# Gate routing pipeline deepened by one group: pick, routing, ranking, placement and row scatter shifted across the tensor, scalar, vector and Pool streams, with the tail schedule rearranged

A Trainium2 kernel in raw Bass, reviewed for correctness before it was run.

## The reference

~~~python
import numpy as np
import jax
import jax.numpy as jnp
def _softmax(x, axis=-1):
    return jax.nn.softmax(x, axis=axis)
def _gelu(x):
    return jax.nn.gelu(x, approximate=True)
def _silu(x):
    return jax.nn.silu(x)
def _sigmoid(x):
    return jax.nn.sigmoid(x)
def _layernorm(x, axis=-1, eps=1e-05):
    m = jnp.mean(x, axis=axis, keepdims=True)
    v = jnp.var(x, axis=axis, keepdims=True)
    return (x - m) / jnp.sqrt(v + eps)
def _scatter_add(tgt, idx, src, axis=0):
    return tgt.at[idx].add(src)
def _segment_sum(src, seg, n):
    return jax.ops.segment_sum(src, seg, n)
kernel_name = 'mk_adj_ffn_d1_adj_r2_c386f8'
def setup_inputs(seed: int=0):
    np.random.seed(seed)
    _w = jnp.asarray
    def _rec_inputs():
        import jax
        import jax.numpy as jnp
        _gk = jax.random.key(seed)
        x = -0.0002928 + 1 * jax.random.normal(jax.random.fold_in(_gk, 1), (64, 128, 128), jnp.float32)
        _a = jax.random.bernoulli(jax.random.fold_in(_gk, 2), 0.015625, (64, 128, 128))
        _a = jnp.logical_or(_a, jnp.swapaxes(_a, -1, -2))
        _a = jnp.logical_or(_a, jnp.eye(128, dtype=bool))
        adj = _a.astype(jnp.int32)
        return (x, adj)
    x, adj = _rec_inputs()
    def _L0_gnn_setup():
        import jax, jax.numpy as jnp
        import numpy as np
        OUT = 128
        NUM_LAYERS = 3
        def _gru_cell(inp, h, w_ih, w_hh, b_ih, b_hh):
            gi = inp @ w_ih.T + b_ih
            gh = h @ w_hh.T + b_hh
            i_r, i_z, i_n = jnp.split(gi, 3, axis=-1)
            h_r, h_z, h_n = jnp.split(gh, 3, axis=-1)
            r = jax.nn.sigmoid(i_r + h_r)
            z = jax.nn.sigmoid(i_z + h_z)
            n = jnp.tanh(i_n + r * h_n)
            return (1.0 - z) * n + z * h
        key = jax.random.key(seed)
        ks = jax.random.split(key, 8)
        B, N, D = (32, 256, 128)
        x = jax.random.normal(ks[0], (B, N, D), dtype=jnp.float32)
        adj = jax.random.randint(ks[1], (B, N, N), 0, 2, dtype=jnp.int32)
        s = 1.0 / np.sqrt(OUT)
        weight = jax.random.uniform(ks[2], (NUM_LAYERS, OUT, OUT), jnp.float32, -s, s)
        w_ih = jax.random.uniform(ks[3], (3 * OUT, OUT), jnp.float32, -s, s)
        w_hh = jax.random.uniform(ks[4], (3 * OUT, OUT), jnp.float32, -s, s)
        b_ih = jax.random.uniform(ks[5], (3 * OUT,), jnp.float32, -s, s)
        b_hh = jax.random.uniform(ks[6], (3 * OUT,), jnp.float32, -s, s)
        return {'x': x, 'adj': adj, 'weight': weight, 'w_ih': w_ih, 'w_hh': w_hh, 'b_ih': b_ih, 'b_hh': b_hh}
    _L0_gnn_all = _L0_gnn_setup()
    _L0_gnn_in = {k: v for k, v in _L0_gnn_all.items() if k in ('weight', 'w_ih', 'w_hh', 'b_ih', 'b_hh')}
    del _L0_gnn_all
    def _L0_ffn_setup():
        import jax, jax.numpy as jnp
        import numpy as np
        C = 128
        HID = 512
        E = 8
        TEMP = 1.0
        key = jax.random.key(seed)
        ks = jax.random.split(key, 7)
        x = jax.random.normal(ks[0], (8, 8192, C), dtype=jnp.float32)
        W1 = jax.random.normal(ks[1], (C, HID), dtype=jnp.float32) * 0.02
        b1 = jnp.zeros((HID,), dtype=jnp.float32)
        Wg = jax.random.normal(ks[2], (HID, E), dtype=jnp.float32) * 0.02
        bg = jnp.zeros((E,), dtype=jnp.float32)
        Wd = jax.random.normal(ks[3], (E, HID, C), dtype=jnp.float32) * 0.02
        bd = jnp.zeros((E, C), dtype=jnp.float32)
        return {'x': x, 'W1': W1, 'b1': b1, 'Wg': Wg, 'bg': bg, 'Wd': Wd, 'bd': bd}
    _L0_ffn_all = _L0_ffn_setup()
    _L0_ffn_in = {k: v for k, v in _L0_ffn_all.items() if k in ('W1', 'b1', 'Wg', 'bg', 'Wd', 'bd')}
    del _L0_ffn_all
    return {'x': x, 'adj': adj, 'L0_gnn_weight': _L0_gnn_in['weight'], 'L0_gnn_w_ih': _L0_gnn_in['w_ih'], 'L0_gnn_w_hh': _L0_gnn_in['w_hh'], 'L0_gnn_b_ih': _L0_gnn_in['b_ih'], 'L0_gnn_b_hh': _L0_gnn_in['b_hh'], 'L0_ffn_W1': _L0_ffn_in['W1'], 'L0_ffn_b1': _L0_ffn_in['b1'], 'L0_ffn_Wg': _L0_ffn_in['Wg'], 'L0_ffn_bg': _L0_ffn_in['bg'], 'L0_ffn_Wd': _L0_ffn_in['Wd'], 'L0_ffn_bd': _L0_ffn_in['bd']}
def reference(x, adj, L0_gnn_weight, L0_gnn_w_ih, L0_gnn_w_hh, L0_gnn_b_ih, L0_gnn_b_hh, L0_ffn_W1, L0_ffn_b1, L0_ffn_Wg, L0_ffn_bg, L0_ffn_Wd, L0_ffn_bd):
    import jax
    import jax.numpy as jnp
    def _L0_gnn_ref(x, adj, weight, w_ih, w_hh, b_ih, b_hh):
        import jax, jax.numpy as jnp
        import numpy as np
        OUT = 128
        NUM_LAYERS = 3
        def _gru_cell(inp, h, w_ih, w_hh, b_ih, b_hh):
            gi = inp @ w_ih.T + b_ih
            gh = h @ w_hh.T + b_hh
            i_r, i_z, i_n = jnp.split(gi, 3, axis=-1)
            h_r, h_z, h_n = jnp.split(gh, 3, axis=-1)
            r = jax.nn.sigmoid(i_r + h_r)
            z = jax.nn.sigmoid(i_z + h_z)
            n = jnp.tanh(i_n + r * h_n)
            return (1.0 - z) * n + z * h
        A = (adj != 0).astype(x.dtype)
        h = x
        L = weight.shape[0]
        for i in range(L):
            m = jnp.einsum('bnd,de->bne', h, weight[i])
            aggr = jnp.einsum('bst,bsd->btd', A, m)
            h = _gru_cell(aggr, h, w_ih, w_hh, b_ih, b_hh)
        return h
    def _L0_ffn_ref(x, W1, b1, Wg, bg, Wd, bd):
        import jax, jax.numpy as jnp
        import numpy as np
        C = 128
        HID = 512
        E = 8
        TEMP = 1.0
        orig_shape = x.shape
        xf = x.reshape(-1, orig_shape[-1])
        H = jax.nn.gelu(xf @ W1 + b1, approximate=False)
        probs = jax.nn.softmax((H @ Wg + bg) / TEMP, axis=-1)
        assign = jnp.argmax(probs, axis=-1)
        out = jnp.zeros_like(xf)
        for e in range(Wd.shape[0]):
            y = H @ Wd[e] + bd[e]
            sel = (assign == e)[:, None]
            out = out + jnp.where(sel, probs[:, e:e + 1] * y, 0.0)
        return out.reshape(orig_shape)
    x = x + _L0_gnn_ref(_layernorm(x, axis=-1), adj, L0_gnn_weight, L0_gnn_w_ih, L0_gnn_w_hh, L0_gnn_b_ih, L0_gnn_b_hh)
    x = x + _L0_ffn_ref(_layernorm(x, axis=-1), L0_ffn_W1, L0_ffn_b1, L0_ffn_Wg, L0_ffn_bg, L0_ffn_Wd, L0_ffn_bd)
    return x
_drawn_inputs = setup_inputs
def setup_inputs(seed=0):
    import zlib
    import numpy as np
    out = dict(_drawn_inputs(seed))
    spreads = {'L0_ffn_b1': (0.0, 0.8), 'L0_ffn_bg': (0.0, 0.5), 'L0_ffn_bd': (0.0, 0.681)}
    factors = {'L0_ffn_W1': 5.896, 'L0_ffn_Wg': 5.659, 'L0_ffn_Wd': 7.728}
    for name, (base, spread) in spreads.items():
        noise = np.random.default_rng([zlib.crc32(name.encode()), seed]).standard_normal(out[name].shape)
        drawn = base * np.exp(spread * noise) if base else spread * noise
        out[name] = jnp.asarray(drawn.astype(out[name].dtype))
    for name, factor in factors.items():
        out[name] = (out[name] * factor).astype(out[name].dtype)
    return out
~~~

## The kernel before

This version passed the check below.

Parts that the change does not touch are left out, as marked.

~~~python
import concourse.bass as bass
from concourse import mybir
from contextlib import ExitStack
fp32 = mybir.dt.float32
f32r = mybir.dt.float32r
bf16 = mybir.dt.bfloat16
i32 = mybir.dt.int32
u32 = mybir.dt.uint32
ALU = mybir.AluOpType
ACT = mybir.ActivationFunctionType
AX = mybir.AxisListType
P = 128
GR = 4
NT = GR * P
LAYERS = 3
QUAD = 4
UNITS = QUAD * LAYERS
def build(nc, x, adj, W, w_ih, w_hh, b_ih, b_hh, W1, b1, Wg, bg, Wd, bd, out):
    GRAPHS = x.shape[0]
    GROUPS = GRAPHS // GR
    QUADS = GROUPS // QUAD
    TOK = GRAPHS * P
    HID = W1.shape[1]
    KC = HID // P
    CT = P // KC
    E = Wd.shape[0]
    EPS = 1e-5
    REGION = TOK + P
    ROW = P + 4
    MEAN, RSTD, PROB, TOKEN = P, P + 1, P + 2, P + 3
    SLOTS = (TOK + E * (P - 1)) // P
    SGROUPS = -(-SLOTS // GR)
    FINE = SGROUPS - 3
    RING = 6
    NOBODY = 1 << 20
    EARLY = 9
    EARLY_SG = (EARLY * GR - E + 1) // GR
    EARLY_SLOTS = EARLY_SG * GR
    LATE_SLOTS = SLOTS - EARLY_SLOTS
    h_out = out.rearrange("a n c -> (a n) c")
    sorted_rows = nc.dram_tensor("sorted_rows", ((E + 1) * REGION, ROW), fp32).ap()
    ctx = ExitStack()
    with ctx:
        def sb(name, shape, dt=fp32):
            return ctx.enter_context(nc.sbuf_tensor(name, shape, dt))
        def sem(name):
            return ctx.enter_context(nc.semaphore(name))
# ... lines 48 to 67 left out
        A = sb("A", [P, QUAD, NT], f32r)
# ... lines 69 to 109 left out
        HT = adj_f[:, 0:2 * KC * NT].rearrange("p (b k n) -> p b k n", b=2, k=KC)
# ... lines 111 to 115 left out
        bank = [ctx.enter_context(nc.psum_tensor(f"bank{i}", [P, NT], fp32)) for i in range(8)]
# ... lines 117 to 154 left out
        UN = UNITS * QUADS
        KINDS = {"all": (0, 1, 2), "first": (0,), "later": (1, 2), "inner": (0, 1), "last": (2,)}
# ... lines 157 to 170 left out
        STATS, SCALE, NORMAL, SPLIT, EDGES = range(5)
        EARLY_STATS = GROUPS - QUAD
        GATE_STATS = 3 + UNITS
        def before_gate(g):
            return GATE_STATS + (g // QUAD) * UNITS + (g % QUAD) * 2
        FFN_WEIGHTS = UN - 9
        def landed(n, ways):
            return (n // ways + 1) * (GR * 16)
        def inside(s, n):
            return 0 <= s < n
        FFN_LOADS = 16 * 6
# ... lines 182 to 189 left out
        def _(sp):
# ... lines 191 to 204 left out
            sp.dma_start(wg_sb[:, :, 0:E], Wg.rearrange("(k p) e -> p k e", p=P)).then_inc(ffn_in, 16)
            sp.dma_start(b1c[:], b1.rearrange("(k p) -> p k", p=P), allow_slow_non_contiguous=True).then_inc(ffn_in, 16)
            sp.dma_start(bd_bc[:], bd.rearrange("e c -> (e c)").partition_broadcast(P)).then_inc(ffn_in, 16)
            sp.dma_start(bg_col[0:E, :], bg.rearrange("(e o) -> e o", o=1)).then_inc(ffn_in, 16)
# ... lines 209 to 218 left out
            sp.wait_ge(tab_ok, 1)
            sp.wait_ge(g_early, EARLY * GR * 16)
            for sg in range(RING):
                load_rows(sg)
# ... lines 223 to 228 left out
            sp.wait_ge(tab_ok, 2)
            sp.wait_ge(g_late, (GROUPS - EARLY) * GR * 16)
            sp.wait_ge(pad_ok, (E + 1) * 16)
            for sg in range(EARLY_SG, SGROUPS):
# ... lines 233 to 236 left out
        def _(pool):
# ... lines 238 to 292 left out
                if s in (2 * UNITS, 3 * UNITS, 4 * UNITS):
                    row_scales(s // UNITS - 2)
            def row_scales(batch):
                var = xrow[:, batch * QUAD * GR:(batch + 1) * QUAD * GR, RSTD]
                pool.wait_ge(g_mv, (batch + 1) * QUAD)
                nc.gpsimd.tensor_scalar(var, var, EPS, None, ALU.add).then_inc(g_nw, 1)
                pool.wait_ge(g_nw, batch + 1)
                nc.gpsimd.tensor_tensor(var, var, half[:], ALU.pow).then_inc(g_rstd, 1)
            def gate_step(s):
                g = s - 3
                if s == 3:
                    row_scales(QUADS - 1)
                if inside(g, GROUPS):
                    if g == 0:
                        pool.wait_ge(g_tok, 1)
                    pool.wait_ge(g_prob, g + 1)
                    pool.wait_ge(g_pos, g + 1)
                    settle(pool)
                    for j in range(GR):
                        nc.gpsimd.indirect_dma_start(
                            out=sorted_rows, out_offset=bass.IndirectOffsetOnAxis(ap=pos[:, g, j:j + 1], axis=0),
                            in_=xrow[:, g * GR + j, :], in_offset=None).then_inc(g_early if g < EARLY else g_late, 16)
            def step(s):
                if inside(s - 1, SGROUPS):
                    b = (s - 1) % 2
                    pool.wait_ge(e_home, s)
                    for j in range(slots(s - 1)):
                        pool.wait_ge(e_yo, (s - 1) * GR + j + 1)
                        settle(pool)
                        nc.gpsimd.indirect_dma_start(
                            out=h_out, out_offset=bass.IndirectOffsetOnAxis(
                                ap=home[:, s - 1, j:j + 1], axis=0),
                            in_=yo[:, b, j, :], in_offset=None, bounds_check=TOK - 1, oob_is_err=False).then_inc(e_out[b], 16)
            for s in range(-3, UN + 1):
                step_gnn(s)
            for s in range(3, GROUPS + 3):
                gate_step(s)
            for s in range(1, SGROUPS + 1):
                step(s)
        @block.tensor
        def _(pe):
            def three(o, w_hi, w_lo, x_hi, x_lo, start, stop):
                nc.tensor.matmul(o, w_hi, x_hi, start=start, stop=False)
                nc.tensor.matmul(o, w_hi, x_lo, start=False, stop=False)
                return nc.tensor.matmul(o, w_lo, x_hi, start=False, stop=stop)
            pe.wait_ge(c_id, 2)
            pe.wait_ge(w_in, 48)
            for k, o in ((0, pR), (1, pZ), (2, pGH)):
                for j in range(3):
                    last = nc.tensor.transpose(o[:, j * P:(j + 1) * P], wraw[:, 3 * k + j, :], ident[:])
                last.then_inc(wt_ps, 1)
            pe.wait_ge(wt_sb, 2)
            for l, o in enumerate((pGI, pAG, pF)):
                nc.tensor.matmul(o[:, 0:3 * P], wT[:, 3 + l, :], wT[:, 0:3, :].rearrange("p g e -> p (g e)"),
                                 start=True, stop=True).then_inc(wf_ps, 1)
            def step_gnn(s):
                g, b = s % QUAD, s % 2
                if exists(s):
# ... lines 351 to 356 left out
                    for k, (o, freed) in enumerate(((pR, r_ok), (pZ, z_ok), (pGH, rhn_ok))):
                        hold(pe, freed, made("all", s - 1))
                        w = slice(k * P, (k + 1) * P)
                        last = three(o[:], whh_hi[:, w], whh_lo[:, w], hT_hi[:, g, :], hT_lo[:, g, :],
                                     start=True, stop=(k == 2))
                    last.then_inc(hh_ps, 1)
                u = s - 3
                if exists(u) and layer(u) == LAYERS - 1:
                    hold(pe, h_ok, made("all", u))
                    hold(pe, x1_ok, made("last", u - 1))
                    for j in range(GR):
                        last = nc.tensor.transpose(pF[:, j * P:(j + 1) * P], hT[:, u % QUAD, j * P:(j + 1) * P], ident[:])
                    last.then_inc(f_ps, 1)
                u = s + 1
# ... lines 371 to 383 left out
                if exists(s):
                    hold(pe, aghi_ok, made("all", s))
                    hold(pe, aglo_ok, made("all", s))
                    for k, (o, done) in enumerate(((pR, r_ps), (pZ, z_ps), (pGI, in_ps))):
# ... lines 388 to 390 left out
                        three(o[:], wf_hi[:, layer(s), w], wf_lo[:, layer(s), w], ag_hi[:, b, :], ag_lo[:, b, :],
                              start=(k == 2), stop=True).then_inc(done, 1)
                if exists(u):
                    if s == -1:
# ... lines 395 to 403 left out
                    for j in range(GR):
                        c = slice(j * P, (j + 1) * P)
                        nc.tensor.matmul(pAG[:, c], hn_hi[:, u % 2, c], A[:, u % QUAD, c], start=True, stop=False)
                        last = nc.tensor.matmul(pAG[:, c], hn_lo[:, u % 2, c], A[:, u % QUAD, c], start=False, stop=True)
                    last.then_inc(ag_ps, 1)
            def turned(g):
                pe.wait_ge(g_xn, g + 1)
                hold(pe, g_xlo, g)
                for j in range(GR):
                    last = nc.tensor.transpose(pT[:, j * P:(j + 1) * P], xn[:, g % 4, j * P:(j + 1) * P], ident[:])
                last.then_inc(g_t, 1)
            HB = (pR, pZ, pGH, pGI)
            def hidden(xb, chunks, done, n=NT):
                for k in chunks:
                    w = slice(k * P, (k + 1) * P)
                    three(HB[k][:, 0:n], w1_hi[:, w], w1_lo[:, w], hT_hi[:, xb, 0:n], hT_lo[:, xb, 0:n],
                          start=True, stop=True).then_inc(done, 1)
            def gate_step(s):
                if inside(s + 1, GROUPS):
                    turned(s + 1)
                if inside(s, GROUPS):
                    if s == 0:
                        pe.wait_ge(w1_hi_done, 1)
                        pe.wait_ge(w1_lo_done, 1)
                        for read in (r_ok, z_ok, rhn_ok, cand_ok):
                            pe.wait_ge(read, UN)
                    pe.wait_ge(g_xhi, s + 1)
                    pe.wait_ge(g_xlo, s + 1)
                    hold(pe, g_h, s * KC - 2)
                    hidden(s % 2, (0, 1), g_w1)
                if inside(s - 1, GROUPS):
                    if s == 1:
                        pe.wait_ge(ffn_in, FFN_LOADS)
                    pe.wait_ge(g_h, s * KC)
                    hold(pe, g_lgT, s - 1)
                    for k in range(KC):
                        last = nc.tensor.matmul(pAG[k * CT:(k + 1) * CT, :], wg_sb[:, k, :], HT[:, (s - 1) % 2, k, :],
                                                start=True, stop=True, tile_position=(0, k * CT))
                    last.then_inc(g_lg, 1)
                if inside(s, GROUPS):
                    hold(pe, g_h, s * KC)
                    hidden(s % 2, (2, 3), g_w1)
                if inside(s - 1, GROUPS):
                    if s == 1:
                        pe.wait_ge(c_dv, 2)
                    pe.wait_ge(g_lgT, s)
                    hold(pe, g_sh, s - 1)
                    for j in range(GR):
                        last = nc.tensor.matmul(pX[:, j * E:(j + 1) * E], lgT[:, j * P:(j + 1) * P], pick[:], start=True, stop=True)
                    last.then_inc(g_pick, 1)
                if inside(s - 2, GROUPS):
                    b = (s - 2) % 2
                    if s == 2:
                        pe.wait_ge(c_msk, 3)
                        pe.wait_ge(x1_ok, GROUPS)
                    pe.wait_ge(g_oh, s - 1)
                    hold(pe, g_pos, s - 2)
                    nc.tensor.matmul(pF[:, 0:(GR + 1) * E], before[:], oh[:, b, :, :].rearrange("p g e -> p (g e)"),
                                     start=True, stop=False)
                    for j in range(1, GR + 1):
                        last = nc.tensor.matmul(pF[:, j * E:(GR + 1) * E], ones[:],
                                                oh[:, b, 0:GR + 1 - j, :].rearrange("p g e -> p (g e)"),
                                                start=False, stop=(j == GR))
                    last.then_inc(g_rk, 1)
            def table(n):
                pe.wait_ge(t_made, n * 3)
                for k in range(3):
                    last = nc.tensor.matmul(pX[0:1, (k + 1) * P:(k + 2) * P], tab[:, k:k + 1], ident[:],
                                            start=True, stop=True)
                last.then_inc(tab_ps, 1)
            def rows_ready(sg):
# ... lines 475 to 477 left out
            def turned_rows(sg):
                pe.wait_ge(e_xn, sg * GR + slots(sg))
                for j in range(slots(sg)):
                    last = nc.tensor.transpose(pT[:, j * P:(j + 1) * P], xn[:, sg % 2, j * P:(j + 1) * P], ident[:])
                last.then_inc(e_t, 1)
            def expert(sg, j, o):
                at = pe.value_load(wd_tab[0:1, sg * GR + j:sg * GR + j + 1], min_val=0, max_val=(E - 1) * KC * P)
                for k in range(KC):
                    last = nc.tensor.matmul(o, HT[:, sg % 2, k, j * P:(j + 1) * P], wd_sb[:, bass.ds(at + k * P, P)],
                                            start=(k == 0), stop=(k == KC - 1))
                return last
# ... lines 489 to 492 left out
            YB = (pF, pX, pAG)
            def step(s):
                if inside(s, SGROUPS):
                    rows_ready(s)
                    if s == 0:
                        pe.wait_ge(g_h, GROUPS * KC)
                    hidden(s % 2, range(KC), e_w1)
                if inside(s + 1, SGROUPS):
                    turned_rows(s + 1)
                if inside(s - 1, SGROUPS):
                    o = (pAG, pF)[(s - 1) % 2]
                    if s - 1 == 0:
                        pe.wait_ge(tab_ok, 1)
                    if s - 1 == 1:
                        pe.wait_ge(g_pos, GROUPS)
                    if s - 1 == EARLY_SG:
                        pe.wait_ge(tab_ok, 2)
# ... lines 510 to 518 left out
            def last_rows():
                one, two = SGROUPS - 2, SGROUPS - 1
                rows_ready(two)
                slot_alone(one, 0)
# ... lines 523 to 527 left out
                slot_alone(one, 3)
                pe.wait_ge(e_h, SGROUPS * KC)
                for j in range(slots(two)):
                    slot_alone(two, j)
            for s in range(-3, UN):
                step_gnn(s)
            for s in range(3):
                step_gnn(UN + s)
                gate_step(s)
            for s in range(3, EARLY + 4):
                gate_step(s)
            table(1)
            for s in range(EARLY + 4, GROUPS):
                gate_step(s)
            step(-1)
            gate_step(GROUPS)
            step(0)
            step(1)
            gate_step(GROUPS + 1)
            step(2)
            table(2)
            for s in range(3, SGROUPS - 1):
                step(s)
            last_rows()
        @block.scalar
        def _(act):
            act.dma_start(bi[:], b_ih.rearrange("(k p) -> p k", p=P), allow_slow_non_contiguous=True).then_inc(b_in, 16)
            act.dma_start(bh[:], b_hh.rearrange("(k p) -> p k", p=P), allow_slow_non_contiguous=True).then_inc(b_in, 16)
            act.wait_ge(wt_ps, 1)
            nc.scalar.activation(wT[:, 0:3, :].rearrange("p g e -> p (g e)"), pR[:, 0:3 * P], ACT.Copy).then_inc(wt_sb, 1)
            act.wait_ge(wt_ps, 3)
            nc.scalar.activation(wT[:, 3:6, :].rearrange("p g e -> p (g e)"), pGH[:, 0:3 * P], ACT.Copy).then_inc(wt_sb, 1)
            nc.scalar.activation(whh_hi[:], pZ[:, 0:3 * P], ACT.Copy).then_inc(whi_done, 1)
            for l, o in enumerate((pGI, pAG, pF)):
                act.wait_ge(wf_ps, l + 1)
                nc.scalar.activation(wf_hi[:, l, :], o[:, 0:3 * P], ACT.Copy).then_inc(whi_done, 1)
            act.wait_ge(c_dv, 1)
            def new_state(u):
                hold(act, cand_ok, made("all", u))
                nc.scalar.activation(n_sb[:, u % 2, :], cand[:, u % 2, :], ACT.Tanh, bias=bi[:, 2:3]).then_inc(n_ok, 1)
            def normalise(u):
                act.wait_ge(shift_ok, 2 * (made("first", u) - QUAD))
                for j in range(GR):
                    last = nc.scalar.activation(xn[:, u % QUAD, j * P:(j + 1) * P], xres[:, graph0(u) + j, :], ACT.Identity,
                                                bias=shift_by[:, u % QUAD, j:j + 1], scale=mv[:, u % QUAD, j, 1:2])
                last.then_inc(xn_ok, 1)
            def rows_high(u):
                hold(act, xn_ok, made("first", u))
                nc.scalar.activation(hn_hi[:, u % 2, :], xn[:, u % QUAD, :], ACT.Copy).then_inc(x0hi_ok, 1)
            def step_gnn(s):
                b, u = s % 2, s + 1
                if exists(s):
                    hold(act, ag_ps, made("all", s))
                    nc.scalar.activation(ag_hi[:, b, :], pAG[:], ACT.Copy).then_inc(aghi_ok, 1)
                if exists(s - 1):
# ... lines 583 to 595 left out
                if exists(s):
                    hold(act, r_ps, made("all", s))
                    nc.scalar.activation(r_sb[:, b, :], pR[:], ACT.Sigmoid, bias=bsum[:, 0:1]).then_inc(r_ok, 1)
                    hold(act, z_ps, made("all", s))
                    nc.scalar.activation(z_sb[:, s % QUAD, :], pZ[:], ACT.Sigmoid, bias=bsum[:, 1:2]).then_inc(z_ok, 1)
                if first(u):
                    act.wait_ge(h0lo_ok, made("first", u))
                    nc.scalar.activation(hT[:, u % QUAD, :], pT[:], ACT.Copy).then_inc(h0_ok, 1)
                u = s - 2
                if exists(u) and layer(u) < LAYERS - 1:
                    hold(act, h_ok, made("all", u))
                    nc.scalar.activation(hT_hi[:, u % QUAD, :], hT[:, u % QUAD, :], ACT.Copy).then_inc(hthi_ok, 1)
                if s >= 3 and first(s + ahead(s)[SPLIT]):
                    rows_high(s + ahead(s)[SPLIT])
                if s == FFN_WEIGHTS:
                    act.wait_ge(ffn_in, FFN_LOADS)
                    nc.scalar.activation(w1_hi[:], w1raw[:], ACT.Copy).then_inc(w1_hi_done, 1)
            def turned_high(g):
                act.wait_ge(g_t, g + 1)
                nc.scalar.activation(hT_hi[:, g % 2, :], pT[:], ACT.Copy).then_inc(g_xhi, 1)
            def gelus(hb, s, chunks, ready, done, n=NT):
                for k in chunks:
                    hold(act, ready, s * KC + k + 1)
                    nc.scalar.activation(HT[:, hb, k, 0:n], HB[k][:, 0:n], ACT.Gelu, bias=b1c[:, k:k + 1]).then_inc(done, 1)
            HB = (pR, pZ, pGH, pGI)
            def gate_step(s):
                if s > 0 and inside(s + 1, GROUPS):
                    turned_high(s + 1)
                if inside(s, GROUPS):
                    hold(act, g_lg, s - 1)
                    gelus(s % 2, s, (0, 1), g_w1, g_h)
                if s == 0:
                    turned_high(1)
                    new_state(UN - 1)
                if inside(s - 1, GROUPS):
                    act.wait_ge(g_lg, s)
                    hold(act, g_pick, s - 1)
                    nc.scalar.activation(lgT[:], pAG[:], ACT.Identity, bias=bg_col[:, 0:1]).then_inc(g_lgT, 1)
                if inside(s - 2, GROUPS):
                    b = (s - 2) % 2
                    act.wait_ge(g_sh, s - 1)
                    hold(act, g_prob, s - 3)
                    nc.scalar.activation(th[:, b, :, :], sh[:, b, :, :], ACT.Tanh, scale=0.5).then_inc(g_th, 1)
                if inside(s, GROUPS):
                    gelus(s % 2, s, (2, 3), g_w1, g_h)
            def step(s):
                if inside(s, SGROUPS):
                    hold(act, e_y, (s - 1) * GR)
                    gelus(s % 2, s, range(KC), e_w1, e_h, cols(s))
                if inside(s + 1, SGROUPS):
                    n = cols(s + 1)
                    act.wait_ge(e_t, s + 2)
                    nc.scalar.activation(hT_hi[:, (s + 1) % 2, 0:n], pT[:, 0:n], ACT.Copy).then_inc(e_xhi, 1)
            for s in range(-3, UN):
                step_gnn(s)
            for s in range(GROUPS):
                gate_step(s)
            step(-1)
            gate_step(GROUPS)
            step(0)
            gate_step(GROUPS + 1)
            for s in range(1, SGROUPS):
                step(s)
        @block.vector
        def _(dve):
            tt, ts = nc.vector.tensor_tensor, nc.vector.tensor_scalar
            stt, red = nc.vector.scalar_tensor_tensor, nc.vector.tensor_reduce
            dve.wait_ge(c_gp, 8)
            def row_stats(u, part):
                dve.wait_ge(data_in, (group(u) + 1) * 32)
                for j in part:
                    last = nc.vector.bn_stats(stats[:, u % QUAD, j, :], xres[:, graph0(u) + j, :])
                if part[-1] == GR - 1:
                    last.then_inc(bn_ok, 1)
            def row_moments(u):
                dve.wait_ge(bn_ok, made("first", u))
                for j in range(GR):
                    last = nc.vector.bn_aggr(mv[:, u % QUAD, j, :], stats[:, u % QUAD, j, :])
                last.then_inc(mv_ok, 1)
            def normalise(u, j):
                return stt(xn[:, u % QUAD, j * P:(j + 1) * P], xres[:, graph0(u) + j, :], mv[:, u % QUAD, j, 0:1],
                           mv[:, u % QUAD, j, 1:2].to_broadcast([P, P]), ALU.subtract, ALU.mult)
            def gate_stats(g, j):
                return nc.vector.bn_stats(gstats[:, g % 2, j, :], xres[:, g * GR + j, :])
            def gate_measured(g):
                dve.wait_ge(x1_ok, g + 1)
# ... lines 682 to 685 left out
            def gate_moments(g):
                dve.wait_ge(g_bn, g + 1)
                for j in range(GR):
                    last = nc.vector.bn_aggr(xrow[:, g * GR + j, MEAN:PROB], gstats[:, g % 2, j, :])
                last.then_inc(g_mv, 1)
            def gate_normal(g, j):
                at = g * GR + j
                return stt(xn[:, g % 4, j * P:(j + 1) * P], xres[:, at, :], xrow[:, at, MEAN:RSTD],
                           xrow[:, at, RSTD:PROB].to_broadcast([P, P]), ALU.subtract, ALU.mult)
            def gate_rows(g):
                dve.wait_ge(g_rstd, g // QUAD + 1)
# ... lines 697 to 702 left out
            def weights_low():
                dve.wait_ge(whi_done, 1)
                tt(whh_lo[:], pZ[:, 0:3 * P], whh_hi[:].bitcast(fp32), ALU.subtract).then_inc(wlo_done, 1)
                dve.wait_ge(b_in, 32)
                tt(bsum[:], bi[:], bh[:], ALU.add).then_inc(c_dv, 1)
                for l, o in enumerate((pGI, pAG, pF)):
                    dve.wait_ge(whi_done, l + 2)
# ... lines 710 to 780 left out
            def between(s):
# ... lines 782 to 785 left out
                if w == 0:
                    dve.wait_ge(c_id, 2)
                    red(pick[:], ident[:].rearrange("p (k c) -> p c k", k=KC)[:, 0:E, :], AX.X, ALU.add).then_inc(c_dv, 1)
                    nc.vector.tensor_copy(rev[:].rearrange("p g e -> p (g e)"), iot[:]).then_inc(tb, 1)
                    ts(tri[:], tri_i[:], 0.0, None, ALU.is_ge).then_inc(t_ch, 1)
                if w == 1:
                    dve.wait_ge(w1_hi_done, 1)
                    tt(w1_lo[:], w1raw[:], w1_hi[:].bitcast(fp32), ALU.subtract).then_inc(w1_lo_done, 1)
                if w == 2:
                    nc.vector.tensor_copy(slot[:], slot_i[:]).then_inc(t_ch, 1)
                    ts(ecap[:], ecap_i[:], float(REGION), None, ALU.mult).then_inc(tb, 1)
                    ts(base[:], ecap_i[:], float(REGION), None, ALU.mult).then_inc(tb, 1)
                if w == 5:
                    nc.vector.tensor_copy(xrow[:, :, TOKEN], ids[:]).then_inc(g_tok, 1)
                if w in (3, 4, 6):
                    gate_rows((3, 4, 6).index(w))
            ROUTE, PLACE, SOFT = 3, 3, 4
            def gate_step(s):
                if s == 2:
                    dve.wait_ge(x1_ok, GROUPS)
                    dve.wait_ge(tb, 3)
                route, place = inside(s - 2, GROUPS), inside(s - 3, GROUPS)
                turn, norm = inside(s + 1, GROUPS), inside(s + 3, GROUPS)
                measured = GROUPS - 1
                stat = s == 2
                b, d = (s - 2) % 2, (s - 3) % 2
                n, m, k = (s - 2) * ROUTE, (s - 3) * PLACE, (s - 2) * SOFT
                lg = pX[:, 0:GR * E].rearrange("p (g e) -> p g e", g=GR)
                if s == 0:
                    gate_measured(GROUPS - 4)
                    gate_measured(GROUPS - 3)
                if s == 1:
                    gate_measured(GROUPS - 2)
                if route:
                    dve.wait_ge(g_pick, s - 1)
                    red(mx[:, b, :], lg, AX.X, ALU.max).then_inc(g_dve, 1)
                if place:
                    dve.wait_ge(g_rk, s - 2)
                    tt(rk[:, d, :, :], pF[:, 0:GR * E].rearrange("p (g e) -> p g e", g=GR),
                       base[:].unsqueeze(1).to_broadcast([P, GR, E]), ALU.add).then_inc(g_place, 1)
                if stat:
                    gate_stats(measured, 0)
                if route:
                    dve.wait_ge(g_dve, n + 1)
                    tt(sh[:, b, :, :], lg, mx[:, b, :].unsqueeze(2).to_broadcast([P, GR, E]),
                       ALU.subtract).then_inc(g_sh, 1)
                if place:
                    dve.wait_ge(g_place, m + 1)
                    tt(base[:], pF[:, GR * E:(GR + 1) * E], base[:], ALU.add).then_inc(g_base, 1)
                    tt(rk[:, d, :, :], rk[:, d, :, :], oh[:, d, 0:GR, :], ALU.mult).then_inc(g_place, 1)
                if stat:
                    gate_stats(measured, 1)
                if route:
                    dve.wait_ge(g_sh, s - 1)
                    stt(mt[:, b, :, :], sh[:, b, :, :], 0.0, rev[:], ALU.is_ge, ALU.mult).then_inc(g_dve, 1)
                if place:
                    dve.wait_ge(g_place, m + 2)
                    red(posf[:, d, :], rk[:, d, :, :], AX.X, ALU.add).then_inc(g_place, 1)
                if stat:
                    gate_stats(measured, 2)
                if route:
                    dve.wait_ge(g_dve, n + 2)
                    red(mv8[:, b, :], mt[:, b, :, :], AX.X, ALU.max).then_inc(g_dve, 1)
                if place:
                    dve.wait_ge(g_place, m + 3)
                    nc.vector.tensor_copy(pos[:, s - 3, :], posf[:, d, :]).then_inc(g_pos, 1)
                if stat:
                    gate_stats(measured, 3).then_inc(g_bn, 1)
                if route:
                    dve.wait_ge(g_dve, n + 3)
                    tt(oh[:, b, 0:GR, :], mt[:, b, :, :], mv8[:, b, :].unsqueeze(2).to_broadcast([P, GR, E]),
                       ALU.is_equal).then_inc(g_oh, 1)
                if stat:
                    gate_moments(measured)
                if turn:
                    turned_low(s + 1)
                if norm:
                    dve.wait_ge(g_rstd, (s + 3) // QUAD + 1)
                    gate_normal(s + 3, 0)
                if norm:
                    gate_normal(s + 3, 1)
                if route:
                    dve.wait_ge(g_th, s - 1)
                    ts(den[:, b, :, :], th[:, b, :, :], -1.0, 1.0, ALU.mult, ALU.add).then_inc(g_pdve, 1)
                if norm:
                    gate_normal(s + 3, 2)
                if route:
                    dve.wait_ge(g_pdve, k + 1)
                    nc.vector.reciprocal(num[:, b, :, :], den[:, b, :, :]).then_inc(g_pdve, 1)
                if norm:
                    gate_normal(s + 3, 3).then_inc(g_xn, 1)
                if route:
                    dve.wait_ge(g_pdve, k + 2)
                    stt(ex[:, b, :, :], th[:, b, :, :], 1.0, num[:, b, :, :], ALU.add, ALU.mult).then_inc(g_pdve, 1)
                if route:
                    dve.wait_ge(g_pdve, k + 3)
                    red(ssum[:, b, :], ex[:, b, :, :], AX.X, ALU.add).then_inc(g_pdve, 1)
                if route:
                    dve.wait_ge(g_pdve, k + 4)
                    nc.vector.reciprocal(xrow[:, (s - 2) * GR:(s - 1) * GR, PROB], ssum[:, b, :]).then_inc(g_prob, 1)
                if place:
                    dve.wait_ge(g_base, s - 2)
            def tabled(first, count, nth):
                dve.wait_ge(tab_ps, nth)
                nc.vector.tensor_copy(tables[:, :, first:first + count],
                                      pX[0:1, P:4 * P].rearrange("o (k p) -> o k p", k=3)[:, :, 0:count]).then_inc(tab_ok, 1)
            def full_blocks():
                tt(nf[:], base[:], ecap[:], ALU.subtract).then_inc(t_ch, 1)
                dve.wait_ge(t_ch, 3)
                nc.vector.tensor_copy(ni[:], nf[:]).then_inc(t_ch, 1)
                dve.wait_ge(t_ch, 4)
                ts(ni[:], ni[:], 7, None, ALU.arith_shift_right).then_inc(t_ch, 1)
                dve.wait_ge(t_ch, 5)
                nc.vector.tensor_copy(nblk[:], ni[:]).then_inc(t_ch, 1)
                dve.wait_ge(t_ch, 6)
                tt(cumt[:], tri[:], nblk[:].unsqueeze(1).to_broadcast([P, E, E]), ALU.mult).then_inc(t_ch, 1)
# ... lines 902 to 927 left out
            def rest():
                nc.vector.tensor_copy(pad_tab[:], base[0:1, :]).then_inc(t_ends, 1)
                tt(nf[:], base[:], ecap[:], ALU.subtract).then_inc(t_late, 1)
                dve.wait_ge(t_late, 1)
# ... lines 932 to 934 left out
                dve.wait_ge(t_late, 3)
                nc.vector.tensor_copy(nf[:], ni[:]).then_inc(t_late, 1)
                dve.wait_ge(t_late, 4)
                tt(nblk[:], nf[:], used[:, 0:E], ALU.subtract).then_inc(t_late, 1)
# ... lines 939 to 958 left out
            def split_rows(sg):
                n = cols(sg)
                dve.wait_ge(e_xhi, sg + 1)
                tt(hT_lo[:, sg % 2, 0:n], pT[:, 0:n], hT_hi[:, sg % 2, 0:n].bitcast(fp32), ALU.subtract).then_inc(e_xlo, 1)
            def step(s):
                fine = s - 1 >= FINE
                if inside(s + 1, SGROUPS) and not fine:
                    split_rows(s + 1)
                if inside(s + 2, SGROUPS):
# ... lines 968 to 970 left out
                    for j in range(slots(s + 2)):
                        ts(xn[:, b, j * P:(j + 1) * P], rows[:, r, j, 0:P], rows[:, r, j, MEAN:MEAN + 1],
                           rows[:, r, j, RSTD:RSTD + 1], ALU.subtract, ALU.mult).then_inc(e_xn, 1)
                if inside(s - 1, SGROUPS):
                    b, r = (s - 1) % 2, (s - 1) % RING
                    o = (pAG, pF)[b]
# ... lines 977 to 980 left out
                    if s - 1 == EARLY_SG:
                        dve.wait_ge(tab_ok, 2)
                    nc.vector.tensor_copy(home[:, s - 1, 0:slots(s - 1)], rows[:, r, 0:slots(s - 1), TOKEN]).then_inc(e_home, 1)
                    def product(j, y):
                        at = dve.value_load(bd_tab[0:1, (s - 1) * GR + j:(s - 1) * GR + j + 1], min_val=0, max_val=(E - 1) * P)
                        tt(yb[:, b, j, :], y, bd_bc[:, bass.ds(at, P)], ALU.add).then_inc(e_yb, 1)
                    def result(j):
                        dve.wait_ge(e_yb, (s - 1) * GR + j + 1)
                        stt(yo[:, b, j, :], yb[:, b, j, :], rows[:, r, j, PROB:PROB + 1], rows[:, r, j, 0:P],
                            ALU.mult, ALU.add).then_inc(e_yo, 1)
                    if fine:
                        for j in range(slots(s - 1)):
# ... lines 993 to 995 left out
                            result(j)
                            if j == 0 and inside(s + 1, SGROUPS):
                                split_rows(s + 1)
                    else:
# ... lines 1000 to 1002 left out
                            product(j, o[:, j * P:(j + 1) * P])
                            result(j - 1)
                        result(GR - 1)
            YB = (pF, pX, pAG)
            for s in range(-3, UN):
                step_gnn(s)
            for s in range(3):
                step_gnn(UN + s)
                gate_step(s)
            for s in range(3, EARLY + 3):
                gate_step(s)
            full_blocks()
            gate_step(EARLY + 3)
            tabled(0, EARLY_SLOTS, 1)
            for s in range(EARLY + 4, GROUPS - 1):
                gate_step(s)
            step(-2)
            gate_step(GROUPS - 1)
            step(-1)
            gate_step(GROUPS)
            step(0)
            gate_step(GROUPS + 1)
            step(1)
            gate_step(GROUPS + 2)
            rest()
            step(2)
            tabled(EARLY_SLOTS, LATE_SLOTS, 2)
            for s in range(3, SGROUPS + 1):
                step(s)
_INS = ['x', 'adj', 'L0_gnn_weight', 'L0_gnn_w_ih', 'L0_gnn_w_hh', 'L0_gnn_b_ih', 'L0_gnn_b_hh',
        'L0_ffn_W1', 'L0_ffn_b1', 'L0_ffn_Wg', 'L0_ffn_bg', 'L0_ffn_Wd', 'L0_ffn_bd']
def kernel(**inputs):
    import numpy as _np
    import concourse.bacc as _bacc
    from concourse import mybir as _mybir
    from concourse.bass_utils import run_bass_kernel_spmd as _run
    nc = _bacc.Bacc("TRN2", target_bir_lowering=False, num_devices=1)
    arrays, args = {}, []
    for name in _INS:
        a = _np.ascontiguousarray(inputs[name])
        arrays[f"in_{name}_dram"] = a
        args.append(nc.dram_tensor(f"in_{name}_dram", a.shape, _mybir.dt.from_np(a.dtype), kind="ExternalInput").ap())
    shape = inputs['x'].shape
    args.append(nc.dram_tensor("out_0_dram", shape, _mybir.dt.float32, kind="ExternalOutput").ap())
# ... lines 1047 to 1050 left out
~~~

## The change

The logit re-layout matmul (`pick`) for a group moves into the following gate step, between the two halves of that step's hidden matmuls. The tensor engine then no longer stalls on the scalar engine's `lgT` copy. Everything downstream (max and softmax on the vector engine, tanh on the scalar engine, ranking, placement, the Pool scatter) shifts by one gate step. The early-table point moves from `EARLY + 3` to `EARLY + 4`, and one more gate step is interleaved with the first expert steps.

~~~diff
--- before.py
+++ after.py
@@ -298,10 +298,10 @@
                 nc.gpsimd.tensor_scalar(var, var, EPS, None, ALU.add).then_inc(g_nw, 1)
                 pool.wait_ge(g_nw, batch + 1)
                 nc.gpsimd.tensor_tensor(var, var, half[:], ALU.pow).then_inc(g_rstd, 1)
             def gate_step(s):
-                g = s - 3
-                if s == 3:
+                g = s - 4
+                if s == 4:
                     row_scales(QUADS - 1)
                 if inside(g, GROUPS):
                     if g == 0:
                         pool.wait_ge(g_tok, 1)
@@ -324,9 +324,9 @@
                                 ap=home[:, s - 1, j:j + 1], axis=0),
                             in_=yo[:, b, j, :], in_offset=None, bounds_check=TOK - 1, oob_is_err=False).then_inc(e_out[b], 16)
             for s in range(-3, UN + 1):
                 step_gnn(s)
-            for s in range(3, GROUPS + 3):
+            for s in range(4, GROUPS + 4):
                 gate_step(s)
             for s in range(1, SGROUPS + 1):
                 step(s)
         @block.tensor
@@ -430,8 +430,16 @@
                     pe.wait_ge(g_xhi, s + 1)
                     pe.wait_ge(g_xlo, s + 1)
                     hold(pe, g_h, s * KC - 2)
                     hidden(s % 2, (0, 1), g_w1)
+                if inside(s - 2, GROUPS):
+                    if s == 2:
+                        pe.wait_ge(c_dv, 2)
+                    pe.wait_ge(g_lgT, s - 1)
+                    hold(pe, g_sh, s - 2)
+                    for j in range(GR):
+                        last = nc.tensor.matmul(pX[:, j * E:(j + 1) * E], lgT[:, j * P:(j + 1) * P], pick[:], start=True, stop=True)
+                    last.then_inc(g_pick, 1)
                 if inside(s - 1, GROUPS):
                     if s == 1:
                         pe.wait_ge(ffn_in, FFN_LOADS)
                     pe.wait_ge(g_h, s * KC)
@@ -442,23 +450,15 @@
                     last.then_inc(g_lg, 1)
                 if inside(s, GROUPS):
                     hold(pe, g_h, s * KC)
                     hidden(s % 2, (2, 3), g_w1)
-                if inside(s - 1, GROUPS):
-                    if s == 1:
-                        pe.wait_ge(c_dv, 2)
-                    pe.wait_ge(g_lgT, s)
-                    hold(pe, g_sh, s - 1)
-                    for j in range(GR):
-                        last = nc.tensor.matmul(pX[:, j * E:(j + 1) * E], lgT[:, j * P:(j + 1) * P], pick[:], start=True, stop=True)
-                    last.then_inc(g_pick, 1)
-                if inside(s - 2, GROUPS):
-                    b = (s - 2) % 2
-                    if s == 2:
+                if inside(s - 3, GROUPS):
+                    b = (s - 3) % 2
+                    if s == 3:
                         pe.wait_ge(c_msk, 3)
                         pe.wait_ge(x1_ok, GROUPS)
-                    pe.wait_ge(g_oh, s - 1)
-                    hold(pe, g_pos, s - 2)
+                    pe.wait_ge(g_oh, s - 2)
+                    hold(pe, g_pos, s - 3)
                     nc.tensor.matmul(pF[:, 0:(GR + 1) * E], before[:], oh[:, b, :, :].rearrange("p g e -> p (g e)"),
                                      start=True, stop=False)
                     for j in range(1, GR + 1):
                         last = nc.tensor.matmul(pF[:, j * E:(GR + 1) * E], ones[:],
@@ -533,21 +533,23 @@
                 step_gnn(s)
             for s in range(3):
                 step_gnn(UN + s)
                 gate_step(s)
-            for s in range(3, EARLY + 4):
+            for s in range(3, EARLY + 5):
                 gate_step(s)
             table(1)
-            for s in range(EARLY + 4, GROUPS):
+            for s in range(EARLY + 5, GROUPS):
                 gate_step(s)
             step(-1)
             gate_step(GROUPS)
             step(0)
+            gate_step(GROUPS + 1)
             step(1)
-            gate_step(GROUPS + 1)
+            gate_step(GROUPS + 2)
             step(2)
+            step(3)
             table(2)
-            for s in range(3, SGROUPS - 1):
+            for s in range(4, SGROUPS - 1):
                 step(s)
             last_rows()
         @block.scalar
         def _(act):
@@ -630,12 +632,12 @@
                 if inside(s - 1, GROUPS):
                     act.wait_ge(g_lg, s)
                     hold(act, g_pick, s - 1)
                     nc.scalar.activation(lgT[:], pAG[:], ACT.Identity, bias=bg_col[:, 0:1]).then_inc(g_lgT, 1)
-                if inside(s - 2, GROUPS):
-                    b = (s - 2) % 2
-                    act.wait_ge(g_sh, s - 1)
-                    hold(act, g_prob, s - 3)
+                if inside(s - 3, GROUPS):
+                    b = (s - 3) % 2
+                    act.wait_ge(g_sh, s - 2)
+                    hold(act, g_prob, s - 4)
                     nc.scalar.activation(th[:, b, :, :], sh[:, b, :, :], ACT.Tanh, scale=0.5).then_inc(g_th, 1)
                 if inside(s, GROUPS):
                     gelus(s % 2, s, (2, 3), g_w1, g_h)
             def step(s):
@@ -653,9 +655,11 @@
             step(-1)
             gate_step(GROUPS)
             step(0)
             gate_step(GROUPS + 1)
-            for s in range(1, SGROUPS):
+            step(1)
+            gate_step(GROUPS + 2)
+            for s in range(2, SGROUPS):
                 step(s)
         @block.vector
         def _(dve):
             tt, ts = nc.vector.tensor_tensor, nc.vector.tensor_scalar
@@ -803,25 +807,25 @@
             def gate_step(s):
                 if s == 2:
                     dve.wait_ge(x1_ok, GROUPS)
                     dve.wait_ge(tb, 3)
-                route, place = inside(s - 2, GROUPS), inside(s - 3, GROUPS)
+                route, place = inside(s - 3, GROUPS), inside(s - 4, GROUPS)
                 turn, norm = inside(s + 1, GROUPS), inside(s + 3, GROUPS)
                 measured = GROUPS - 1
                 stat = s == 2
-                b, d = (s - 2) % 2, (s - 3) % 2
-                n, m, k = (s - 2) * ROUTE, (s - 3) * PLACE, (s - 2) * SOFT
+                b, d = (s - 3) % 2, (s - 4) % 2
+                n, m, k = (s - 3) * ROUTE, (s - 4) * PLACE, (s - 3) * SOFT
                 lg = pX[:, 0:GR * E].rearrange("p (g e) -> p g e", g=GR)
                 if s == 0:
                     gate_measured(GROUPS - 4)
                     gate_measured(GROUPS - 3)
                 if s == 1:
                     gate_measured(GROUPS - 2)
                 if route:
-                    dve.wait_ge(g_pick, s - 1)
+                    dve.wait_ge(g_pick, s - 2)
                     red(mx[:, b, :], lg, AX.X, ALU.max).then_inc(g_dve, 1)
                 if place:
-                    dve.wait_ge(g_rk, s - 2)
+                    dve.wait_ge(g_rk, s - 3)
                     tt(rk[:, d, :, :], pF[:, 0:GR * E].rearrange("p (g e) -> p g e", g=GR),
                        base[:].unsqueeze(1).to_broadcast([P, GR, E]), ALU.add).then_inc(g_place, 1)
                 if stat:
                     gate_stats(measured, 0)
@@ -835,9 +839,9 @@
                     tt(rk[:, d, :, :], rk[:, d, :, :], oh[:, d, 0:GR, :], ALU.mult).then_inc(g_place, 1)
                 if stat:
                     gate_stats(measured, 1)
                 if route:
-                    dve.wait_ge(g_sh, s - 1)
+                    dve.wait_ge(g_sh, s - 2)
                     stt(mt[:, b, :, :], sh[:, b, :, :], 0.0, rev[:], ALU.is_ge, ALU.mult).then_inc(g_dve, 1)
                 if place:
                     dve.wait_ge(g_place, m + 2)
                     red(posf[:, d, :], rk[:, d, :, :], AX.X, ALU.add).then_inc(g_place, 1)
@@ -847,9 +851,9 @@
                     dve.wait_ge(g_dve, n + 2)
                     red(mv8[:, b, :], mt[:, b, :, :], AX.X, ALU.max).then_inc(g_dve, 1)
                 if place:
                     dve.wait_ge(g_place, m + 3)
-                    nc.vector.tensor_copy(pos[:, s - 3, :], posf[:, d, :]).then_inc(g_pos, 1)
+                    nc.vector.tensor_copy(pos[:, s - 4, :], posf[:, d, :]).then_inc(g_pos, 1)
                 if stat:
                     gate_stats(measured, 3).then_inc(g_bn, 1)
                 if route:
                     dve.wait_ge(g_dve, n + 3)
@@ -864,9 +868,9 @@
                     gate_normal(s + 3, 0)
                 if norm:
                     gate_normal(s + 3, 1)
                 if route:
-                    dve.wait_ge(g_th, s - 1)
+                    dve.wait_ge(g_th, s - 2)
                     ts(den[:, b, :, :], th[:, b, :, :], -1.0, 1.0, ALU.mult, ALU.add).then_inc(g_pdve, 1)
                 if norm:
                     gate_normal(s + 3, 2)
                 if route:
@@ -881,11 +885,11 @@
                     dve.wait_ge(g_pdve, k + 3)
                     red(ssum[:, b, :], ex[:, b, :, :], AX.X, ALU.add).then_inc(g_pdve, 1)
                 if route:
                     dve.wait_ge(g_pdve, k + 4)
-                    nc.vector.reciprocal(xrow[:, (s - 2) * GR:(s - 1) * GR, PROB], ssum[:, b, :]).then_inc(g_prob, 1)
+                    nc.vector.reciprocal(xrow[:, (s - 3) * GR:(s - 2) * GR, PROB], ssum[:, b, :]).then_inc(g_prob, 1)
                 if place:
-                    dve.wait_ge(g_base, s - 2)
+                    dve.wait_ge(g_base, s - 3)
             def tabled(first, count, nth):
                 dve.wait_ge(tab_ps, nth)
                 nc.vector.tensor_copy(tables[:, :, first:first + count],
                                       pX[0:1, P:4 * P].rearrange("o (k p) -> o k p", k=3)[:, :, 0:count]).then_inc(tab_ok, 1)
@@ -1008,14 +1012,14 @@
                 step_gnn(s)
             for s in range(3):
                 step_gnn(UN + s)
                 gate_step(s)
-            for s in range(3, EARLY + 3):
+            for s in range(3, EARLY + 4):
                 gate_step(s)
             full_blocks()
-            gate_step(EARLY + 3)
+            gate_step(EARLY + 4)
             tabled(0, EARLY_SLOTS, 1)
-            for s in range(EARLY + 4, GROUPS - 1):
+            for s in range(EARLY + 5, GROUPS - 1):
                 gate_step(s)
             step(-2)
             gate_step(GROUPS - 1)
             step(-1)
@@ -1023,12 +1027,14 @@
             step(0)
             gate_step(GROUPS + 1)
             step(1)
             gate_step(GROUPS + 2)
+            step(2)
+            gate_step(GROUPS + 3)
             rest()
-            step(2)
+            step(3)
             tabled(EARLY_SLOTS, LATE_SLOTS, 2)
-            for s in range(3, SGROUPS + 1):
+            for s in range(4, SGROUPS + 1):
                 step(s)
 _INS = ['x', 'adj', 'L0_gnn_weight', 'L0_gnn_w_ih', 'L0_gnn_w_hh', 'L0_gnn_b_ih', 'L0_gnn_b_hh',
         'L0_ffn_W1', 'L0_ffn_b1', 'L0_ffn_Wg', 'L0_ffn_bg', 'L0_ffn_Wd', 'L0_ffn_bd']
 def kernel(**inputs):
~~~

## The check

The check is the build for the chip, then a run in the instruction-level simulator with its race detector on. The run must end, and the outputs must be finite and agree with the reference within bounds. The ways it can end:

A. it passes
B. a data race: two accesses to the same memory (SBUF, PSUM or DRAM) that nothing orders, a PSUM bank conflict among them
C. a semaphore race: a wait that different increments can meet, or an increment or clear that is not ordered with a wait and can change what the wait sees
D. deadlock or hang: instructions wait on each other for ever, whether the build finds the cycle, the simulator stops, or the run times out
E. NaN or inf turns up in an output or on the way
F. wrong values: finite, but they differ from the reference by more than the check allows
G. a read of memory that was never written or still holds another tile's data, or an access out of bounds
H. the build refuses the kernel: no space, an operand or instruction that the hardware rules do not allow, or a check of the builder such as low-precision accumulation
I. the chip stops the program with an error

## The review, before the run

Sizes: GROUPS = 16, KC = 4, E = 8, SLOTS = 71, SGROUPS = 18, EARLY = 9, EARLY_SG = 7, UN = 48.

**Steady state, checked safe**
- `lgT` has one buffer. The scalar engine writes group s-1 after `hold(act, g_pick, s - 1)`. PE issues pick(s-2) before the gate matmul of s-1, so there is neither a cycle nor an overwrite.
- `pAG`: the gate matmul of s-1 holds `g_lgT` at s-1, so group s-2 has been copied out.
- `pX`: pick(s-2) holds `g_sh` at s-2. The vector engine reads group s-3 after `g_pick >= s - 2`.
- `sh`, `th`, `oh` keep two buffers. The waits `g_th >= s - 2`, `g_prob` at s-4 and `g_rk >= s - 3` each cover the reader two groups back.
- `pF` ranking: rank(s-3) holds `g_pos` at s-3, and placement of s-4 waits `g_rk >= s - 3`.
- Step 2 on the vector engine now runs the group-15 statistics without routing. `g_bn`, `g_mv` and Pool's `row_scales(3)` still chain, and nothing in them waits for a scatter.
- `xrow[:, (s - 3) * GR:(s - 2) * GR, PROB]` and `pos[:, s - 4, :]` index the right groups. Pool's range 4..19 scatters groups 0..15.

**Early table, checked safe**
- Placement of group 8 now falls in vector gate step 12, and `full_blocks()` follows it.
- PE's `table(1)` comes after gate step 13. There pick(11) held `g_sh >= 11`, so no vector read of bank `pX` is open.
- The next vector read of `pX` is `tabled`, which waits on `tab_ps`. pick(12) needs `g_sh >= 12`, which comes after `tabled`.

**Tail, engine by engine**
- PE runs gate 16, step 0, gate 17 (pick 15, rank 14), step 1, gate 18 (rank 15), step 2, step 3, `table(2)`.
- The scalar engine runs step 1, gate 18 (tanh 15), step 2.
- The vector engine runs step 1, gate 18 (route 15, place 14), step 2, gate 19 (place 15), `rest()`, step 3.

Everything through PE gate 18 resolves. rank(15) needs `g_oh >= 16` and `g_pos >= 15`, both from vector gate 18.

**Least trusted place: PE step 2**

Its expert product for slot group 1 goes to `pF`, because `o = (pAG, pF)[(s - 1) % 2]`. It is guarded by the unchanged lines `if s - 1 == 1:` and `pe.wait_ge(g_pos, GROUPS)`. So PE needs `g_pos` at 16 before it may overwrite the rank results.

`g_pos` rises once per placement trip, at `nc.vector.tensor_copy(pos[:, s - 4, :], ...)`. Vector gate 18 places group 14 and brings it to 15. The sixteenth increment comes only in `gate_step(GROUPS + 3)`, where s - 4 = 15.

The new vector order puts `step(2)` before that gate step. Vector step 2 handles slot group s - 1 = 1. It adds the bias to `o[:, j * P:(j + 1) * P]`, which is `pF`, so it must wait for PE's `e_y` increments for that group. That wait lies in the omitted lines, but the data cannot be consumed without it.

The cycle is therefore:
- PE step 2 waits for `g_pos` = 16 from vector gate 19.
- Vector gate 19 sits behind vector step 2 in program order.
- Vector step 2 waits for slot group 1's products, which PE issues only after its own wait.

Pool cannot break the cycle, since its scatter of group 15 also waits for `g_pos >= 16`. The scalar engine stops at step 3 on `hold(act, e_y, (s - 1) * GR)`, which needs 8.

In the old order placement of 15 was in `gate_step(GROUPS + 2)`, ahead of vector `step(2)`, so the same PE wait could be met. The wait is also right in itself: without it PE would overwrite rank(15) in `pF` before placement reads it. The cure is to run vector `gate_step(GROUPS + 3)` before its `step(2)`.

Numerics, shapes and dtypes are unchanged. No earlier race turned up in the shifted waits.

Chances: A 3%, B 2%, C 1%, D 92%, E 0%, F 1%, G 1%, H 0%, I 0%.

Forecast: D.

## The result

The version deadlocked.

~~~text
DeadlockException: Deadlock detected!
simulate(): machine quiescent with 5 timeline(s) still parked — deadlock:
  core 0 I-10799: parked on SemWait { wait: SyncWait { sync_type: semaphore, id: 194, ant_name: Some("e_y"), wait_mode: sem_ge_imm, wait_value: Some(8), wait_reg: None }, receive_overhead_ns: 11 }
  core 0 I-1890: parked on SemWait { wait: SyncWait { sync_type: semaphore, id: 169, ant_name: Some("g_pos"), wait_mode: sem_ge_imm, wait_value: Some(16), wait_reg: None }, receive_overhead_ns: 8 }
  core 0 I-437: parked on SemWait { wait: SyncWait { sync_type: semaphore, id: 183, ant_name: Some("t_ends"), wait_mode: sem_ge_imm, wait_value: Some(1), wait_reg: None }, receive_overhead_ns: 0 }
  core 0 I-5289: parked on SemWait { wait: SyncWait { sync_type: semaphore, id: 169, ant_name: Some("g_pos"), wait_mode: sem_ge_imm, wait_value: Some(16), wait_reg: None }, receive_overhead_ns: 12 }
  core 0 I-8960: parked on SemWait { wait: SyncWait { sync_type: semaphore, id: 194, ant_name: Some("e_y"), wait_mode: sem_ge_imm, wait_value: Some(8), wait_reg: None }, receive_overhead_ns: 4 }
  Core 0: DVE waits for PE, PE waits for DVE.
  The program has branches, so an instruction said to be still to come may never run.
  Core 0: DVE is stuck at I-10799 (TensorLoad, kernel.py:989): e_y (Sem194) is 4 and must be >= 8. PE I-5429 (Matmult, kernel.py:486) would add 4, but comes 44 instructions after I-5289, where PE is stuck; 24 more instructions would add to it.
  Core 0: PE is stuck at I-5289 (EventSemaphore, just before kernel.py:484): g_pos (Sem169) is 15 and must be >= 16. DVE I-10870 (TensorCopy, kernel.py:855) would add 1, but comes 28 instructions after I-10799, where DVE is stuck.
  Core 0: PL is stuck at I-1890 (EventSemaphore, just before kernel.py:312): g_pos (Sem169) is 15 and must be >= 16. DVE I-10870 (TensorCopy, kernel.py:855) would add 1, but comes 28 instructions after I-10799, where DVE is stuck.
  Core 0: SP is stuck at I-437 (TensorLoad, kernel.py:225): t_ends (Sem183) is 0 and must be >= 1. DVE I-10872 (TensorCopy, kernel.py:933) would add 1, but comes 29 instructions after I-10799, where DVE is stuck.
  Core 0: ACT is stuck at I-8960 (EventSemaphore, just before kernel.py:621): e_y (Sem194) is 4 and must be >= 8. PE I-5429 (Matmult, kernel.py:486) would add 4, but comes 44 instructions after I-5289, where PE is stuck; 24 more instructions would add to it.
~~~

## The repair

A later version passed the same check. Against the failing version:

~~~diff
--- before.py
+++ after.py
@@ -1022,21 +1022,21 @@
                 gate_step(s)
             step(-2)
             gate_step(GROUPS - 1)
             step(-1)
             gate_step(GROUPS)
             step(0)
             gate_step(GROUPS + 1)
             step(1)
             gate_step(GROUPS + 2)
-            step(2)
             gate_step(GROUPS + 3)
             rest()
+            step(2)
             step(3)
             tabled(EARLY_SLOTS, LATE_SLOTS, 2)
             for s in range(4, SGROUPS + 1):
                 step(s)
 _INS = ['x', 'adj', 'L0_gnn_weight', 'L0_gnn_w_ih', 'L0_gnn_w_hh', 'L0_gnn_b_ih', 'L0_gnn_b_hh',
         'L0_ffn_W1', 'L0_ffn_b1', 'L0_ffn_Wg', 'L0_ffn_bg', 'L0_ffn_Wd', 'L0_ffn_bd']
 def kernel(**inputs):
     import numpy as _np
     import concourse.bacc as _bacc
~~~

## Why

The change pushes routing and placement one gate step later. On the vector engine, `place` becomes `inside(s - 4, GROUPS)`. With GROUPS = 16, group 15 is therefore placed in `gate_step(GROUPS + 3)`, where before it was placed in `gate_step(GROUPS + 2)`.

The tail of the vector stream then reads, in code order:

~~~python
            step(1)
            gate_step(GROUPS + 2)
            step(2)
            gate_step(GROUPS + 3)
            rest()
            step(3)
~~~

Step 2 finishes slot group 1 (s - 1 = 1), and it stands ahead of the last placement.

On the tensor engine, step 2 also handles slot group 1. Its order is the wait `if s - 1 == 1:` / `pe.wait_ge(g_pos, GROUPS)`, then the expert matmuls into `o = (pAG, pF)[(s - 1) % 2]`, which is `pF`. Those matmuls carry the `e_y` increments.

With both orders placed, the cycle follows:

- PE stands before the matmuls and needs `g_pos` at 16. The placement copy `nc.vector.tensor_copy(pos[:, s - 4, :], ...)` adds one per group, so `gate_step(GROUPS + 2)`, which places group 14, leaves it at 15. The tool reports "g_pos (Sem169) is 15 and must be >= 16".
- The vector engine stands in step 2 at the `value_load` of `product` and needs slot group 1's products. The tool reports "e_y (Sem194) is 4 and must be >= 8". The 4 is slot group 0.
- The missing `g_pos` increment "comes 28 instructions after I-10799, where DVE is stuck". The missing `e_y` increment "comes 44 instructions after I-5289, where PE is stuck".

The other three engines are held up by this pair and are not part of the cycle:

- Pool needs `g_pos` at 16 to scatter group 15.
- The scalar engine, in step 3, waits on `hold(act, e_y, (s - 1) * GR)`, which is 8.
- SP waits for `t_ends`, which `rest()` raises on the vector engine after the stuck point.

The repair moves one line. `step(2)` leaves its place before `gate_step(GROUPS + 3)` and goes after `rest()`. Group 15's placement now stands before the vector engine's wait for slot group 1.

That placement needs `g_rk` at 16. It comes from PE's `gate_step(GROUPS + 2)`, which stands before PE's `step(2)`. So `g_pos` reaches 16, PE passes its wait, and the products follow.

This cures the fault and does not merely silence the check. The PE wait stays, and it is needed, because slot group 1's products overwrite the `pF` bank from which placement of group 15 reads its ranks. Deleting that wait would have taken away the only ordering visible between the two (not run).

Moving `step(2)` past `rest()` as well restores the old order of gate step, `rest()`, `step(2)`. Whether `step(2)` directly after `gate_step(GROUPS + 3)` and before `rest()` would also pass is not run. The cycle shown does not require `rest()` to come first.

The shifted waits, the moved `pick` block, the early-table shift to `EARLY + 4` and the new Pool range have no part in the deadlock beyond making the pipeline one step longer. The repair leaves them all alone, and the version with them passed.

The vector `e_y` wait and the `e_y` increments lie in parts left out. The tool's text ties them to the lines named above. No run shows the speed of either schedule.

## On a chip

A chip would hang too: the two engines run separate instruction streams, and each waits for an increment that sits behind the other's wait. This rests on the code, on the tool's cycle and on the Trainium skill ("Debugging Trainium Hangs"), which lists unsatisfiable semaphore waits as a cause of hangs; no chip run is shown.

## The review in hindsight

The review was right in letter, place and mechanism. The deciding step was to write out the tail order of PE, the scalar engine and the vector engine and count one semaphore through it: "Vector gate 18 places group 14 and brings it to 15. The sixteenth increment comes only in `gate_step(GROUPS + 3)`". It then set that against the unchanged PE wait `pe.wait_ge(g_pos, GROUPS)` and saw the vector `step(2)` standing between.

The tool confirmed the count of `g_pos` at 15. It also showed `e_y` at 4, a value that the review had not stated, against the 8 that the review named for the scalar engine. It also confirmed the predicted stops of Pool and of the scalar engine at step 3. The vector wait on `e_y` was inferred from the use of `pF`, since its line is left out, and the inference held. The proposed cure, to run `gate_step(GROUPS + 3)` before the vector `step(2)`, agrees with the repair.

SP was not traced. It too was parked, on `t_ends`, but as a victim, so the forecast did not depend on it.

## What to carry to other kernels

When a software pipeline gains a stage, the last trip of the stages behind it moves later on the engines that run them. List the tail of each stream again and find where the final increment of each semaphore now falls.

Pay most attention to unchanged waits for a full count, such as `pe.wait_ge(g_pos, GROUPS)`. The engine that gives the last increment must not stand behind work that the waiter produces only after that wait. If it does, reorder the stream and keep the wait, because the wait may be guarding a bank that is used again.
